# A change to a kernel

A Trainium2 kernel in raw Bass. Each change is traced through the code before it is run; then its result is given, and at the end why.

## The inputs

From the reference program:

~~~python
kernel_name = 'mk_perceiver_d2_seqx_r4_c3dc92'
~~~

The reference program's inputs, by name, type and shape:

~~~text
x: float32 [1, 128, 512]
ctx_2048: float32 [1, 12544, 512]
itok_BxS_0_1023: int32 [1, 128]
L0_xattn_W_kvc: float32 [512, 128]
L0_xattn_W_dq: float32 [512, 192]
L0_xattn_W_uq: float32 [192, 2048]
L0_xattn_W_qr: float32 [192, 1024]
L0_xattn_W_uk: float32 [128, 2048]
L0_xattn_W_kr: float32 [128, 64]
L0_xattn_W_uv: float32 [128, 2048]
L0_xattn_W_o: float32 [2048, 512]
L0_attn_proj_w: float32 [512, 512]
L0_attn_proj_b: float32 [512]
L0_attn_qkv_w: float32 [1536, 512]
L0_attn_qkv_b: float32 [1536]
L0_attn_attn_out_w: float32 [512, 512]
L0_attn_attn_out_b: float32 [512]
L0_attn_ln_g: float32 [512]
L0_attn_ln_b: float32 [512]
L0_attn_in_proj_w: float32 [2048, 512]
L0_attn_conv_w: float32 [1024, 4]
L0_attn_conv_b: float32 [1024]
L0_attn_x_proj_w: float32 [160, 1024]
L0_attn_dt_proj_w: float32 [1024, 128]
L0_attn_dt_proj_b: float32 [1024]
L0_attn_A_log: float32 [1024, 16]
L0_attn_D: float32 [1024]
L0_attn_out_proj_w: float32 [512, 1024]
L0_ffn_w1: float32 [1408, 512]
L0_ffn_w2: float32 [1408, 512]
L0_ffn_w3: float32 [512, 1408]
L1_xattn_wq: float32 [512, 512]
L1_xattn_bq: float32 [512]
L1_xattn_wkv: float32 [1024, 512]
L1_xattn_bkv: float32 [1024]
L1_xattn_wp: float32 [512, 512]
L1_xattn_bp: float32 [512]
L1_attn_wq_a: float32 [512, 384]
L1_attn_q_a_ln_w: float32 [384]
L1_attn_wq_b: float32 [384, 3072]
L1_attn_wkv_a: float32 [512, 192]
L1_attn_kv_a_ln_w: float32 [128]
L1_attn_wkv_b: float32 [128, 4096]
L1_attn_wo: float32 [2048, 512]
L1_ffn_router_w: float32 [32, 512]
L1_ffn_e_bias: float32 [32]
L1_ffn_W_gate: float32 [32, 512, 256]
L1_ffn_W_up: float32 [32, 512, 256]
L1_ffn_W_down: float32 [32, 256, 512]
L1_ffn_shared_gate: float32 [512, 512]
L1_ffn_shared_up: float32 [512, 512]
L1_ffn_shared_down: float32 [512, 512]
~~~

## The kernel

This version passes the check below. Parts that the changes do not touch are left out, as marked.

~~~python
from contextlib import ExitStack
import numpy as np
import concourse.bass as bass
from concourse import mybir
ALU = mybir.AluOpType
ACT = mybir.ActivationFunctionType
F32 = mybir.dt.float32
I32 = mybir.dt.int32
U32 = mybir.dt.uint32
F32R = mybir.dt.float32r
BF16 = mybir.dt.bfloat16
F16 = mybir.dt.float16
AX = mybir.AxisListType.X
P = 128
D = 512
KC = D // P
H = 16
LK = 12544
WIN = 9
TB = 8
NB = P // TB
WK = WIN * TB
FF = 1408
FM = FF // P
DI = 1024
DC = DI // P
# ... lines 27 to 41 stand in the diff
             kb=36736, s=42496, pT=32128, ocT=34176, ohT=38784)
L0A_W = dict(proj=21888, qkv=23936, ao=30080, inp=32128, xp=40320, dt=41600, out=42624, rows=46720)
L0A_T = dict(hT=16896, qkT=17408, v=18432, p=18944, pT=19968, cT=20992, ao=16896,
             u=17408, sz=18456, uc=19480, dl=20504, ud=21528, Bb=22552, Cb=24600, dA=26648,
# ... lines 46 to 54 stand in the diff
MOE_W = dict(ring=25344, router=41344, sg=41472, su=43520, sd=45568, eb=47616)
MOE_T = dict(msk=12288, big=13376, sm=15424, eg=16000, hh=16512, hT=17024, sgt=17536)
BIG = 48768
SLOT = 3072
SLOTS = 4
# ... lines 60 to 62 left out
        self.sem, self.names, self.n = sem, names, 0
        self.at = {name: i + 1 for i, name in enumerate(names)}
        assert len(self.at) == len(names)
    def done(self, name):
        assert self.names[self.n] == name, (self.names[self.n], name)
        self.n += 1
        return self.sem, 1
    def __getitem__(self, name):
        return self.sem, self.at[name]
PE_STEPS = [
# ... lines 73 to 79 stand in the diff
    "qn0 qa0 g1 g3 g5 g7 kb P0 PT0 oc oh0",
    "P1 wr0 z2 cs2 wr1 wr2 y_exp2 eA2 Bb2 Cb2 wt0 wt1 dA0 dA1 dA2 dA3 dA4 dA5 dA6 dA7 wt2",
    "e3",
    "wqT4",
    "qn5 kn5 v5 P5a P5b PT5 o5",
    "rt6 sg6"]
DVE_STEPS = [
    "idx xn0 xT0 qc0 qn0 qr0 qa0 g0 g2 g4 g6 g8 kc kr krT kb sub0 P0 PT0 oc oh0 x1",
# ... lines 88 to 94 stand in the diff
def build(nc, A, out):
    with ExitStack() as st:
        def sb(name, shape, dt=F32):
            return st.enter_context(nc.sbuf_tensor(name, shape, dt))
        def sem(name):
            return st.enter_context(nc.semaphore(name))
        big = sb("big", [P, BIG])
        base = nc.sbuf_base - 4 * BIG
# ... lines 103 to 116 stand in the diff
        cst = sb("cst", [P, 721])
        ones = sb("ones", [P, P])
        cols = sb("cols", [P, 204])
        sc = sb("sc", [P, 128])
# ... lines 121 to 126 left out
        pk = st.enter_context(nc.psum_tensor("pk", [P, 8, 512], F32))
        ident = cst[:, 0:128]
        ropeT = cst[:, 128:256]
        before = cst[:, 256:384]
        causal = cst[:, 384:512]
        ropet = cst[:, 512:640]
        same = cst[:, 640:712]
        jrow = cst[:, 712:721]
        def R(off, *shape, rows=P):
            n = 1
            for s in shape:
                n *= s
            v = big[0:rows, off:off + n]
            if len(shape) == 1:
                return v
            names = "abcd"[:len(shape)]
# ... lines 143 to 151 stand in the diff
        pool_s = Steps(sem("pool_steps"), POOL_STEPS)
# ... lines 153 to 157 left out
        gathered = sem("gathered")
# ... lines 159 to 186 stand in the diff
        hT_done = sem("expert_h_turned")
        hTc_done = sem("expert_hT_copied")
        dn_done = sem("expert_down_done")
        L = loads
        block = st.enter_context(nc.Block())
        @block.sync
        def _(sp):
            def load(dst, name, group):
                sp.dma_start(dst, A[name]).then_inc(L[group], 16)
            load(xres[:, :], "x", "x")
            load(cst[:, :], "cst", "cst")
            sp.dma_start(seg_i[:, 0:1], A["seg"].rearrange("a t -> t a")).then_inc(L["seg"], 16)
            sp.dma_start(seg_i[:, 1:1 + P], A["seg"].broadcast_to([P, P])).then_inc(L["seg"], 16)
# ... lines 200 to 213 left out
            sp.wait_ge(*dve_s["x1"])
            sp.dma_start(R(w["rows"], 4 * D), A["rows0"].broadcast_to([P, 4 * D])).then_inc(L["rows0"], 16)
# ... lines 216 to 222 left out
            sp.wait_ge(*dve_s["x2"])
            w = L1X_W
            load(R(w["wq"], 2048), "wq", "l1x_w")
# ... lines 226 to 248 stand in the diff
            load(R(w["kbv"], 2048), "kbv", "l1a_k")
            load(R(w["wo"], 8192), "wo5", "l1a_o")
            w = MOE_W
            load(R(w["router"], 128), "router", "shared")
# ... lines 253 to 255 left out
            sp.dma_start(R(w["eb"], NE), A["ebias"].broadcast_to([P, NE])).then_inc(L["shared"], 16)
            sp.wait_ge(*pe_s["qp5"])
            GU = 2 * 2 * P * KC
            moe = A["moe"]
            for s in range(SLOTS):
                sp.dma_start(R(MOE_W["ring"] + s * SLOT, GU), moe[s, :, 0:GU]).then_inc(L[f"gate_up{s}"], 16)
                sp.dma_start(R(MOE_W["ring"] + s * SLOT + GU, SLOT - GU), moe[s, :, GU:SLOT]).then_inc(L[f"down{s}"], 16)
            sp.wait_ge(*dve_s["x5"])
            sp.dma_start(R(MOE_T["msk"], 1088), A["moec"].broadcast_to([P, 1088])).then_inc(L["shared"], 16)
            with sp.Fori(1, NE // SLOTS) as i:
                for s in range(SLOTS):
                    weights = moe[bass.ds(i * SLOTS + s, 1)].rearrange("a p n -> (a p) n")
# ... lines 268 to 275 left out
        def _(pool):
# ... lines 277 to 297 left out
            for c in range(DC):
# ... lines 299 to 304 left out
                nc.gpsimd.tensor_tensor(R(t["dB"] + (c % 2) * 2048, NS, P),
                                        ud[:, c, :].unsqueeze(1).broadcast_to([P, NS, P]), Bb,
# ... lines 307 to 354 stand in the diff
        @block.tensor
        def _(pe):
            mm = nc.tensor.matmul
            def turn(dst, src, n=P):
                return nc.tensor.transpose(dst, src, ident[0:n, 0:n])
            def turn_x(k, bank, src=xn, name=None):
                pe.wait_ge(*dve_s[f"xn{k}"])
                for c in range(KC):
                    m = turn(pk[:, bank, c * P:(c + 1) * P], src[:, c * P:(c + 1) * P])
                m.then_inc(*pe_s.done(f"xT{k}"))
            def project_T(bank, w, x, cols_, kcs, m0=0):
                for m_ in range(cols_):
                    for c in range(kcs):
                        m = mm(pk[:, bank + m_ // 4, (m_ % 4) * P:(m_ % 4 + 1) * P],
                               w[:, c, (m0 + m_) * P:(m0 + m_ + 1) * P], x[:, c, :],
                               start=(c == 0), stop=(c == kcs - 1))
                return m
            def project(bank, w, x, n, kcs, n0=0, start=True, stop=True):
                for c in range(kcs):
                    m = mm(pk[:, bank, 0:n], x[:, c, :], w[:, c, n0:n0 + n],
                           start=(start and c == 0), stop=(stop and c == kcs - 1),
                           skip_group_check=not (start and stop))
                return m
# ... lines 378 to 497 left out
            pr = R(t["p"], 8, P)
# ... lines 499 to 502 left out
            pT = R(t["pT"], 8, P)
# ... lines 504 to 555 left out
            project_T(0, R(w["w1"], KC, FF), xT, FM, KC).then_inc(*pe_s.done("x13"))
            project_T(3, R(w["w2"], KC, FF), xT, FM, KC).then_inc(*pe_s.done("x23"))
            pe.wait_ge(*dve_s["h3"])
            pe.wait_ge(*act_s["wt2"])
            project(6, R(w["w3"], FM, D), R(t["h"], FM, P), D, FM).then_inc(*pe_s.done("y3"))
            w, t = L1X_W, L1X_T
            pe.wait_ge(*dve_s["wq4"])
            wq, wp = R(w["wq"], KC, D), R(w["wp"], KC, D)
            for c in range(KC):
                for m_ in range(KC):
                    m = turn(pk[:, c, m_ * P:(m_ + 1) * P], wq[:, m_, c * P:(c + 1) * P])
            m.then_inc(*pe_s.done("wqT4"))
            pe.wait_ge(*dve_s["x3"])
            for c in range(KC):
# ... lines 570 to 696 stand in the diff
            pe.wait_ge(L["l1a_q"], 64)
            project(1, R(w["qa"], KC, 384), xT, 384, KC).then_inc(*pe_s.done("ql5"))
            project(2, R(w["kva"], KC, 256), xT, 256, KC).then_inc(*pe_s.done("ckv5"))
            pe.wait_ge(*dve_s["ql5"])
            ql = R(t["ql"], 3, P)
# ... lines 702 to 706 left out
            turn(pk[:, 4, P:2 * P], R(t["kpe"], P)).then_inc(*pe_s.done("kT5"))
            pe.wait_ge(*dve_s["kT5"])
            qlT = R(t["qlT"], 3, P)
            project_T(0, R(w["qbn"], 3, 2048), qlT, H, 3).then_inc(*pe_s.done("qn5"))
# ... lines 711 to 728 left out
            pr = R(t["p"], H, P)
# ... lines 730 to 736 left out
            v, pT = R(t["v"], H, P), R(t["kn"], H, P)
# ... lines 738 to 757 left out
            def turn_h(e, s):
                hh = R(t["hh"] + (s % 2) * 256, 2, P)
# ... lines 760 to 799 left out
        def _(act):
            def copy(dst, src):
                return nc.scalar.activation(dst, src, ACT.Copy)
# ... lines 803 to 832 left out
            def ternary_round(k, n):
                wk = R(FFN_W[n], 5632)
                nc.scalar.activation(wk, wk, ACT.Identity, scale=sc[:, 112 + k:113 + k],
                                     bias=sc[:, 116:117]).then_inc(*act_s.done(f"wr{k}"))
# ... lines 837 to 862 left out
            for c in range(DC):
# ... lines 864 to 868 left out
                for s in range(NS):
                    m = nc.scalar.activation(dA[:, s, :], dl[:, c, :], ACT.Exp,
                                             scale=cols[:, 76 + c * NS + s:77 + c * NS + s])
# ... lines 872 to 875 left out
            nc.scalar.activation(e[:, 0:1024], pk[:, 0:2, :], ACT.Sigmoid)
# ... lines 877 to 958 stand in the diff
            two("v5", t["v"], 4).then_inc(*act_s.done("v5"))
            for k, half in enumerate("ab"):
                act.wait_ge(*dve_s["sub5" + half])
                p5 = R(t["p"] + 1024 * k, 1024)
                nc.scalar.activation(p5, p5, ACT.Exp, scale=float(192.0 ** -0.5)).then_inc(*act_s.done("P5" + half))
# ... lines 964 to 992 left out
        def _(dve):
            V = nc.vector
            n_chain = [0]
            def link(ins):
                n_chain[0] += 1
                ins.then_inc(dve_chain, 1)
                dve.wait_ge(dve_chain, n_chain[0])
            def step(ins, name):
                ins.then_inc(*dve_s.done(name))
                dve.wait_ge(*dve_s[name])
# ... lines 1003 to 1016 left out
            def bc(ap, *shape):
                return ap.broadcast_to(list(shape))
# ... lines 1019 to 1122 left out
            step(V.tensor_copy(R(t["pT"], 2, 512), pk[:, 0:2, :]), "PT1")
# ... lines 1124 to 1229 left out
            wq, wp = R(L1X_W["wq"], KC, D), R(L1X_W["wp"], KC, D)
# ... lines 1231 to 1238 left out
            dve.wait_ge(L["l1x_kv"], 32)
# ... lines 1240 to 1362 stand in the diff
            link(V.bn_aggr(sc[:, 8:10], bn[:, :]))
# ... lines 1364 to 1367 left out
            dve.wait_ge(L["l1a_k"], 48)
            ql, ckv = R(t["ql"], 384), R(t["ckv"], 256)
# ... lines 1370 to 1381 left out
            step(V.scalar_tensor_tensor(out=ql, in0=ql, scalar=rstd[:, 6:7], in1=R(t["rows"], 384), op0=ALU.mult, op1=ALU.mult), "ql5")
            link(V.scalar_tensor_tensor(out=ckv[:, 0:P], in0=ckv[:, 0:P], scalar=rstd[:, 7:8], in1=R(t["rows"] + 384, P), op0=ALU.mult, op1=ALU.mult))
# ... lines 1384 to 1493 left out
def kernel(**inputs):
    import concourse.bacc as bacc
    from concourse.bass_utils import run_bass_kernel_spmd as run
    I = {k: np.asarray(v) for k, v in inputs.items()}
# ... lines 1498 to 1506 left out
    same = (np.arange(P)[:, None] % TB == np.arange(WK)[None, :] % TB)
# ... lines 1508 to 1546 left out
    kb = I[p + "wkv_b"].reshape(P, H, 2 * P)
# ... lines 1548 to 1564 left out
    A = {k: nc.dram_tensor("in_" + k, v.shape, mybir.dt.from_np(v.dtype), kind="ExternalInput").ap() for k, v in a.items()}
# ... lines 1566 to 1569 left out
~~~

## The check

Each version is built for the chip and then run in the instruction-level simulator with its race detector on. The run must end, and the outputs must be finite and agree with the reference within bounds. A version can fail by a data race, a semaphore race, a deadlock, NaN or inf, wrong values, a read of memory that it has not written, or a refusal by the build. The simulator fills memory that was never written with NaN and refuses most reads of bytes that still belong to an earlier tile.

## Change 1, to the kernel above

~~~diff
--- before.py
+++ after.py
@@ -27,15 +27,13 @@
 NS = 16
 NE = 32
 CAP = 5
-TA, TBB = 4, 3
-STEP = (TA + TBB) * P
-STEPS = LK // STEP
-VW = 97
-VL = 65
+KB = 512
+BLOCKS = (LK + KB - 1) // KB
+KEYS = [min(KB, LK - b * KB) for b in range(BLOCKS)]
+TILES = [n // P for n in KEYS]
+NT = LK // P
 MAGIC = 12582912.0
 NEG = 1.0e30
-SPLITS = [[], [0, 1], [2, 3], [], [0], [1, 2], [3], []]
-SHIFT = 15
 L0X_W = dict(dq=0, uq=768, qr=4864, uk=8960, kr=11008, kvc=11136, uv=11648, wo=13696)
 L0X_T = dict(g=32128, gT=36736, g2=41344, qn=42496, qr=44544, qa=46592,
              kcT=768, kcb=8320, kr=1920, krT=3072, krm=4864, vm=6016, vneg=7168,
@@ -46,9 +44,10 @@
              dB=32128, h=36224, hc=38272)
 FFN_W = dict(w1=0, w2=5632, w3=11264)
 FFN_T = dict(t=16896, e=16896, h=18304)
-L1X_W = dict(raw_kv=33536, wq=42752, wp=44800, rows=46848, ctx=40704)
-L1X_T = dict(v=11264, vf=16696, p=17720, pT=21816, o=22840, m=24392, qf=11264, ql=11776)
-L1X_R = dict(k=0, qs=7168, qh=12288, wh=25344, wl=29440, chA=33536, clA=35584, chB=37632, clB=39168)
+L1X_W = dict(raw_kv=33536, wq=42752, wp=44800, rows=46848, raw=(19712, 21760))
+L1X_T = dict(wqT=8192, k=(0, 2048), v=(4096, 6144), kb=(8192, 10240), vb=(12288, 14336), p=(16384, 18432),
+             oT=20480, rec=20992, qT=23808, mx=41728)
+L1X_R = dict(wh=25344, wl=29440, ch=(33536, 35584), cl=(37632, 39680), mrow=24320, ones=24832, mh=24960)
 L1A_W = dict(qa=25344, qbn=26880, qbp=33024, kva=39168, kbk=0, kbv=2048, wo=4096)
 L1A_T = dict(ql=12288, qlT=12672, ckv=13056, kT=13312, kpe=13568, p=13696, qn=15744, qp=17792,
              kn=19840, v=21888, rows=23936)
@@ -73,7 +72,7 @@
     "xT0 q_latent0 q_nope0 q_rope0 q_abs0 g0 g1 g2 g3 g4 g5 g6 g7 g8 kc kr krT kb S0 PT0 oc oh0 y0",
     "xT1 h1 qk1 v1 S1 PT1 c1 ao1 xT2 u2 gam2 z2 dt2 bc2 dl2 B2 C2 ys0 ys1 ys2 ys3 ys4 ys5 ys6 ys7 y2",
     "xT3 x13 x23 y3",
-    "wqT4 wpT4 xT4 q4 oT4 y4",
+    "wqT4 wpT4 xT4 q4 m4 oq4 oT4 y4",
     "xT5 ql5 ckv5 qlT5 kT5 qn5 qp5 kn5 S5 v5 PT5 o5 y5",
     "xT6 rt6 sg6 su6 sd6 pos6"]
 ACT_STEPS = [
@@ -88,7 +87,7 @@
     "xn1 xT1 h1 qk1 v1 sub1 P1 PT1 c1 ao1 xn2 xT2 wsum2 gam2 u2 conv2 wc0 dtbc2 wc1 dlin2 sp2 delta2 ud2 Bb2 Cb2 "
     "hc0 hc1 hc2 hc3 hc4 hc5 hc6 hc7 y2s y2 wc2 x2",
     "xn3 xT3 wq4 h3 kv4 x3",
-    "wqT4 wpT4 xn4 xT4 q4 o4 oT4 x4",
+    "wqT4 wpT4 xn4 xT4 q4 xm4 m4 on4 o4 oT4 x4",
     "xn5 xT5 ql5 kpe5 kT5 qn5 qp5 kn5 sub5a sub5b v5 P5a P5b PT5 o5 x5",
     "xn6 xT6 sel6 sg6 x6"]
 POOL_STEPS = ["dB0 dB1 dB2 dB3 dB4 dB5 dB6 dB7"]
@@ -103,14 +102,13 @@
         def half_tensor(name, off, *shape):
             return nc.alloc_sbuf_tensor_at(name, [P, *shape], F32R, offset=base + 4 * off)
         r = L1X_R
-        k_stack = [half_tensor("k_stack_a", r["k"], 4, 2, TA * P),
-                   half_tensor("k_stack_b", r["k"] + 8 * TA * P, 4, 2, TBB * P)]
-        q_stack = half_tensor("q_stack", r["qs"], H, 2, P)
-        q_h = half_tensor("q_h", r["qh"], 4, P)
         wkv_h = half_tensor("wkv_h", r["wh"], KC, 2 * D)
         wkv_l = half_tensor("wkv_l", r["wl"], KC, 2 * D)
-        ctx_h = [half_tensor("ctx_h_a", r["chA"], KC, TA * P), half_tensor("ctx_h_b", r["chB"], KC, TBB * P)]
-        ctx_l = [half_tensor("ctx_l_a", r["clA"], KC, TA * P), half_tensor("ctx_l_b", r["clB"], KC, TBB * P)]
+        ctx_h = [half_tensor("ctx_h_a", r["ch"][0], KC, KB), half_tensor("ctx_h_b", r["ch"][1], KC, KB)]
+        ctx_l = [half_tensor("ctx_l_a", r["cl"][0], KC, KB), half_tensor("ctx_l_b", r["cl"][1], KC, KB)]
+        neg_max_rows = half_tensor("neg_max_rows", r["mrow"], 512)
+        ones_r = half_tensor("ones_r", r["ones"], P)
+        neg_max_h = half_tensor("neg_max_h", r["mh"], H)
         xres = sb("xres", [P, D])
         xn = sb("xn", [P, D])
         xT = sb("xT", [P, KC, P])
@@ -143,9 +141,16 @@
             return v.rearrange(f"p ({' '.join(names)}) -> p {' '.join(names)}",
                                **dict(zip(names, shape)))
         rows0 = R(L0A_W["rows"], 4 * D)
-        vs_parts = [R(L1X_T["v"], TA * H * VW // 2).bitcast(BF16).rearrange("p (a b c) -> p a b c", a=TA, b=H),
-                    R(L1X_T["v"] + TA * H * VW // 2, TBB * H * VW // 2).bitcast(BF16).rearrange("p (a b c) -> p a b c", a=TBB, b=H)]
-        pT_parts = R(L1X_T["pT"], 1024).bitcast(F16).rearrange("p (a b c d) -> p a b c d", a=2, b=2, c=4)
+        ctx_raw = [R(o, KC, KB) for o in L1X_W["raw"]]
+        k_new = [R(o, 4, KB) for o in L1X_T["k"]]
+        v_new = [R(o, 4, D) for o in L1X_T["v"]]
+        k_old = [R(o, 4, KB) for o in L1X_T["kb"]]
+        v_old = [R(o, 4, D) for o in L1X_T["vb"]]
+        p_T = [R(o, 4, 512) for o in L1X_T["p"]]
+        qT = R(L1X_T["qT"], 4, P)
+        peak = R(L1X_T["mx"], BLOCKS, H)
+        k_spill = nc.dram_tensor("k_spill", (BLOCKS, P, 4, KB), F32).ap()
+        v_spill = nc.dram_tensor("v_spill", (BLOCKS, P, 4, D), F32).ap()
         pe_s = Steps(sem("pe_steps"), PE_STEPS)
         act_s = Steps(sem("act_steps"), ACT_STEPS)
         dve_s = Steps(sem("dve_steps"), DVE_STEPS)
@@ -159,28 +164,33 @@
         gathered2 = sem("gathered2")
         loads = {n: sem("ld_" + n) for n in (
             "x cst seg l0x_a l0x_b l0x_c l0x_d l0x_o cols rows0 l0a_a l0a_b l0a_c l0a_d w1 w2 w3 l1x_w l1x_kv "
-            "ctx l1a_q l1a_k l1a_o shared gate_up0 gate_up1 gate_up2 gate_up3 down0 down1 down2 down3").split()}
+            "ctx0 ctx1 l1a_q l1a_k l1a_o shared gate_up0 gate_up1 gate_up2 gate_up3 down0 down1 down2 down3").split()}
         stored = sem("stored")
-        s_done = sem("scores_done")
-        k_done = sem("k_projected")
-        k_copied = sem("k_copied")
-        k_upper = sem("k_upper_written")
-        v_done = sem("v_projected")
-        v_copied = sem("values_copied")
-        v_split = sem("v_split")
         ctx_upper = sem("ctx_upper_written")
         ctx_split = sem("ctx_split")
-        pool_chain = sem("pool_chain")
+        proj_done = sem("keys_values_projected")
+        proj_copied = sem("keys_values_copied")
+        k_spilled = [sem("keys_spilled_even"), sem("keys_spilled_odd")]
+        v_spilled = [sem("values_spilled_even"), sem("values_spilled_odd")]
+        s_done = sem("scores_done")
+        max_done = sem("block_max_done")
+        k_back = [sem("keys_loaded_even"), sem("keys_loaded_odd")]
+        v_back = [sem("values_loaded_even"), sem("values_loaded_odd")]
+        st_done = sem("turned_scores_done")
         exp_done = sem("weights_done")
-        negm_done = sem("max_done")
-        corr_done = sem("correction_done")
-        t_done = sem("weights_turned")
-        t_upper = sem("turned_upper_written")
-        t_copied = sem("turned_split")
         pv_done = sem("values_summed")
-        o_scaled = sem("sum_scaled")
-        o_done = sem("sum_taken")
-        loop_chain = sem("loop_chain")
+        first_q = [8 * b for b in range(BLOCKS)]
+        PROJECTED = first_q[-1] + 4 + TILES[-1]
+        def quanta(b):
+            order = []
+            for g in range(4):
+                order.append(("k", g))
+                if g < TILES[b]:
+                    order.append(("v", g))
+            return order
+        def copied_after(b, what, g):
+            return first_q[b] + quanta(b).index((what, g)) + 1
+        first_t = [4 * b for b in range(BLOCKS)]
         gu_done = sem("gate_up_done")
         eg_done = sem("expert_exp_done")
         h_done = sem("expert_h_done")
@@ -226,23 +236,43 @@
             load(R(w["wp"], 2048), "wp", "l1x_w")
             load(R(w["raw_kv"], 4096), "wkv", "l1x_kv")
             sp.dma_start(R(w["rows"], 1024), A["rows4"].broadcast_to([P, 1024])).then_inc(L["l1x_kv"], 16)
-            raw = R(w["ctx"], KC, TA * P)
-            def ctx_tile(start, tiles):
-                sp.dma_start(raw[:, :, 0:tiles * P], A["ctxT"][:, :, bass.ds(start, tiles * P)]).then_inc(L["ctx"], 16)
-            ctx_tile(0, TA)
-            sp.wait_ge(ctx_split, 4)
-            ctx_tile(TA * P, TBB)
-            with sp.Fori(1, STEPS) as i:
-                sp.wait_ge(ctx_split, i * 8)
-                ctx_tile(i * STEP, TA)
-                sp.wait_ge(ctx_split, i * 8 + 4)
-                ctx_tile(i * STEP + TA * P, TBB)
-            sp.wait_ge(k_done, 8 * (STEPS - 1) + 8)
+            def ctx_block(b):
+                sp.dma_start(ctx_raw[b % 2][:, :, 0:KEYS[b]], A["ctxT"][:, :, b * KB:b * KB + KEYS[b]]).then_inc(L[f"ctx{b % 2}"], 16)
+            def spill(b):
+                n, nt = KEYS[b], TILES[b]
+                sp.wait_ge(proj_copied, copied_after(b, "k", 3))
+                sp.dma_start(k_spill[b, :, :, 0:n], k_new[b % 2][:, :, 0:n]).then_inc(k_spilled[b % 2], 16)
+                sp.wait_ge(proj_copied, copied_after(b, "v", nt - 1))
+                sp.dma_start(v_spill[b, :, 0:nt, :], v_new[b % 2][:, 0:nt, :]).then_inc(v_spilled[b % 2], 16)
+            def fetch(b):
+                n, nt = KEYS[b], TILES[b]
+                if b < 2:
+                    sp.wait_ge(*dve_s["q4"])
+                else:
+                    sp.wait_ge(st_done, first_t[b - 1])
+                sp.wait_ge(k_spilled[b % 2], 16 * (b // 2 + 1))
+                sp.dma_start(k_old[b % 2][:, :, 0:n], k_spill[b, :, :, 0:n]).then_inc(k_back[b % 2], 16)
+                if b >= 2:
+                    sp.wait_ge(pv_done, first_t[b - 1])
+                sp.wait_ge(v_spilled[b % 2], 16 * (b // 2 + 1))
+                sp.dma_start(v_old[b % 2][:, 0:nt, :], v_spill[b, :, 0:nt, :]).then_inc(v_back[b % 2], 16)
+            ctx_block(0)
+            ctx_block(1)
+            for b in range(BLOCKS):
+                if b + 2 < BLOCKS:
+                    sp.wait_ge(ctx_split, b + 1)
+                    ctx_block(b + 2)
+                spill(b)
+            fetch(0)
+            fetch(1)
+            sp.wait_ge(proj_done, PROJECTED)
             w = L1A_W
             load(R(w["qa"], 1536), "qa5", "l1a_q")
             load(R(w["kva"], 1024), "kva", "l1a_q")
             load(R(w["qbn"], 6144), "qbn", "l1a_q")
             load(R(w["qbp"], 6144), "qbp", "l1a_q")
+            for b in range(2, BLOCKS):
+                fetch(b)
             sp.wait_ge(*dve_s["x4"])
             sp.dma_start(R(L1A_T["rows"], D), A["rows5"].broadcast_to([P, D])).then_inc(L["l1a_k"], 16)
             load(R(w["kbk"], 2048), "kbk", "l1a_k")
@@ -307,48 +337,11 @@
                                         ALU.mult).then_inc(*pool_s.done(f"dB{c}"))
             inverse_root(3, 3)
             inverse_root(4, 4)
-            raw = R(L1X_W["ctx"], KC, TA * P)
-            tiles = (TA, TBB)
-            vf = R(L1X_T["vf"], 2, 512)
-            def ctx_lower(half, c, before_):
-                n = tiles[half] * P
-                pool.wait_ge(ctx_upper, before_ + 1)
-                nc.gpsimd.tensor_tensor(ctx_l[half][:, c, :], raw[:, c, 0:n], ctx_h[half][:, c, :].bitcast(F32),
-                                        ALU.subtract).then_inc(ctx_split, 1)
-            def v_parts(half, kt, buf, before_):
-                one = ones[:, 0:32].unsqueeze(1).broadcast_to([P, H, 32])
-                v3 = vs_parts[half][:, kt, :, :]
-                x = vf[:, buf, :].rearrange("p (h d) -> p h d", h=H)
-                pool.wait_ge(v_copied, before_ + 1)
-                nc.gpsimd.tensor_tensor(v3[:, :, 0:32], x, one, ALU.mult).then_inc(pool_chain, 1)
-                pool.wait_ge(pool_chain, before_ * 3 + 1)
-                nc.gpsimd.tensor_tensor(x, x, v3[:, :, 0:32], ALU.subtract).then_inc(pool_chain, 1)
-                pool.wait_ge(pool_chain, before_ * 3 + 2)
-                nc.gpsimd.tensor_tensor(v3[:, :, 33:65], x, one, ALU.mult).then_inc(pool_chain, 1)
-                pool.wait_ge(pool_chain, before_ * 3 + 3)
-                nc.gpsimd.tensor_tensor(v3[:, :, 65:97], x, v3[:, :, 33:65], ALU.subtract).then_inc(v_split, 1)
-            for c in range(KC):
-                ctx_lower(0, c, c)
-            for c in range(KC):
-                ctx_lower(1, c, 4 + c)
-            pool.wait_ge(*dve_s["q4"])
-            for g in range(4):
-                v_parts(0, g, g % 2, g)
-            def unit(u, i, last=False):
-                half, g = u // 4, u % 4
-                nxt = 1 - half
-                if not last:
-                    for c in SPLITS[u]:
-                        ctx_lower(half, c, i * 8 + (8 + 4 * half + c))
-                if not (last and half == 1) and g < tiles[nxt]:
-                    v_parts(nxt, g, u % 2, i * 7 + (4 + u if u < 4 else 3 + u))
-            unit(0, 0)
-            with pool.Fori(0, STEPS - 1) as i:
-                for u in range(1, 8):
-                    unit(u, i)
-                unit(0, i + 1)
-            for u in range(1, 8):
-                unit(u, STEPS - 1, last=True)
+            for b in range(BLOCKS):
+                n = KEYS[b]
+                pool.wait_ge(ctx_upper, b + 1)
+                nc.gpsimd.tensor_tensor(ctx_l[b % 2][:, :, 0:n], ctx_raw[b % 2][:, :, 0:n],
+                                        ctx_h[b % 2][:, :, 0:n].bitcast(F32), ALU.subtract).then_inc(ctx_split, 1)
             inverse_root(5, 5)
             inverse_root(6, 6, 2)
             inverse_root(7, 8)
@@ -570,127 +563,109 @@
                 for m_ in range(KC):
                     m = turn(pk[:, 4 + c, m_ * P:(m_ + 1) * P], wp[:, m_, c * P:(c + 1) * P])
             m.then_inc(*pe_s.done("wpT4"))
+            def project_keys(b, g):
+                n = KEYS[b]
+                i = copied_after(b, "k", g) - 1
+                if i >= 4:
+                    pe.wait_ge(proj_copied, i - 3)
+                gs = slice(g * P, (g + 1) * P)
+                for c in range(KC):
+                    for j, (a, x) in enumerate(((wkv_h, ctx_h), (wkv_l, ctx_h), (wkv_h, ctx_l))):
+                        m = mm(pk[:, 4 + i % 4, 0:n], a[:, c, gs], x[b % 2][:, c, 0:n],
+                               start=(c == 0 and j == 0), stop=(c == KC - 1 and j == 2))
+                m.then_inc(proj_done, 1)
+            def project_values(b, kt):
+                i = copied_after(b, "v", kt) - 1
+                if i >= 4:
+                    pe.wait_ge(proj_copied, i - 3)
+                ks = slice(kt * P, (kt + 1) * P)
+                for c in range(KC):
+                    for j, (x, a) in enumerate(((ctx_h, wkv_h), (ctx_h, wkv_l), (ctx_l, wkv_h))):
+                        m = mm(pk[:, 4 + i % 4, :], x[b % 2][:, c, ks], a[:, c, D:2 * D],
+                               start=(c == 0 and j == 0), stop=(c == KC - 1 and j == 2))
+                m.then_inc(proj_done, 1)
+            def scores(b, g):
+                n = KEYS[b]
+                pe.wait_ge(proj_copied, copied_after(b, "k", g))
+                if 4 * b + g:
+                    pe.wait_ge(max_done, 4 * b + g)
+                for j in range(4):
+                    r = slice(32 * j, 32 * j + 32)
+                    m = mm(pk[:, j, 0:n], qT[r, g, :], k_new[b % 2][r, g, 0:n], start=True, stop=True)
+                m.then_inc(s_done, 1)
+            def turned_scores(T):
+                b, kt = T // 4, T % 4
+                if kt == 0:
+                    pe.wait_ge(k_back[b % 2], 16 * (b // 2 + 1))
+                if T >= 1:
+                    pe.wait_ge(exp_done, 2 * T - 1)
+                for j in range(4):
+                    r = slice(32 * j, 32 * j + 32)
+                    mm(pk[:, (4 * T + j) % 6, :], ones_r[r, :], neg_max_rows[r, :], start=True, stop=False,
+                       skip_group_check=True)
+                for g in range(4):
+                    for j in range(4):
+                        r = slice(32 * j, 32 * j + 32)
+                        m = mm(pk[:, (4 * T + j) % 6, g * P:(g + 1) * P], k_old[b % 2][r, g, kt * P:(kt + 1) * P],
+                               qT[r, g, :], start=False, stop=(g == 3), skip_group_check=True)
+                m.then_inc(st_done, 1)
+            def weigh(T):
+                b, kt = T // 4, T % 4
+                if kt == 0:
+                    pe.wait_ge(v_back[b % 2], 16 * (b // 2 + 1))
+                pe.wait_ge(exp_done, 2 * T + 2)
+                for g in range(4):
+                    for j in range(4):
+                        h = 4 * g + j
+                        mm(pk[32 * j:32 * j + 32, 6, g * P:(g + 1) * P], v_old[b % 2][:, kt, 32 * h:32 * h + 32],
+                           p_T[T % 2][:, j, g * P:(g + 1) * P], start=(T == 0 and g == 0), stop=(T == NT - 1),
+                           skip_group_check=True)
+                for j in range(4):
+                    m = mm(pk[32 * j:32 * j + 32, 7, :], ones[:, 0:32], p_T[T % 2][:, j, :], start=(T == 0),
+                           stop=(T == NT - 1), skip_group_check=True)
+                m.then_inc(pv_done, 1)
+            def quantum(b, what, g):
+                (project_keys if what == "k" else project_values)(b, g)
             pe.wait_ge(*dve_s["wqT4"])
             pe.wait_ge(*act_s["wqT4"])
+            pe.wait_ge(*dve_s["wpT4"])
+            pe.wait_ge(*dve_s["kv4"])
+            pe.wait_ge(ctx_split, 1)
+            for what, g in quanta(0):
+                quantum(0, what, g)
             turn_x(4, 0)
             pe.wait_ge(*dve_s["xT4"])
-            pe.wait_ge(*dve_s["wpT4"])
-            project_T(1, R(t["p"], KC, D), xT, 4, KC).then_inc(*pe_s.done("q4"))
-            pr = (R(t["p"], 4, 512), R(t["p"] + 2048, 4, 512))
-            tiles = (TA, TBB)
-            def k_part(half, g, chunks=range(KC), bank=4):
-                n = tiles[half] * P
-                gs = slice(g * P, (g + 1) * P)
-                for c in chunks:
-                    for j, (a, b) in enumerate(((wkv_h, ctx_h), (wkv_l, ctx_h), (wkv_h, ctx_l))):
-                        m = mm(pk[:, bank, 0:n], a[:, c, gs], b[half][:, c, :],
-                               start=(c == 0 and j == 0), stop=(c == KC - 1 and j == 2))
-                if c == KC - 1:
-                    m.then_inc(k_done, 1)
-            def v_part(half, kt, bank=4):
-                ks = slice(kt * P, (kt + 1) * P)
-                for c in range(KC):
-                    for j, (a, b) in enumerate(((ctx_h, wkv_h), (ctx_h, wkv_l), (ctx_l, wkv_h))):
-                        m = mm(pk[:, bank, :], a[half][:, c, ks], b[:, c, D:2 * D],
-                               start=(c == 0 and j == 0), stop=(c == KC - 1 and j == 2))
-                m.then_inc(v_done, 1)
-            pe.wait_ge(ctx_split, 4)
+            project_T(1, R(t["wqT"], KC, D), xT, 4, KC).then_inc(*pe_s.done("q4"))
+            pe.wait_ge(*dve_s["q4"])
+            for b in range(1, BLOCKS):
+                pe.wait_ge(ctx_split, b + 1)
+                for what, g in quanta(b):
+                    quantum(b, what, g)
+                    if what == "k":
+                        scores(b - 1, g)
             for g in range(4):
-                k_part(0, g, bank=4 + g)
-            pe.wait_ge(*dve_s["q4"])
-            for kt in range(4):
-                v_part(0, kt, bank=kt)
-            def next_keys(u, i, chunks):
-                if u == 0:
-                    pe.wait_ge(ctx_split, i * 8 + 8)
-                if u == 4:
-                    pe.wait_ge(ctx_split, i * 8 + 12)
-                pe.wait_ge(v_copied, i * 7 + (4 + u if u < 4 else 3 + u))
-                pe.wait_ge(k_copied, i * 8 + (u + 4))
-                k_part(1 - u // 4, u % 4, chunks)
-            def unit(u, i, first=False, last=False, prev=None):
-                n_ = i * 8 + u
-                half, g = u // 4, u % 4
-                nt = tiles[half]
-                turn_w, weigh, pt = values(*(prev or (u, i)))
-                nxt = 1 - half
-                project_next = not (last and half == 1)
-                if project_next and u != 4:
-                    next_keys(u, i, (0, 1))
-                if not first:
-                    pe.wait_ge(exp_done, n_)
-                    turn_w(0)
-                    turn_w(1)
-                if project_next and u != 4:
-                    k_part(nxt, g, (2, 3))
-                if last and u == 4:
-                    pe.wait_ge(k_copied, n_ + 4)
-                for hh in range(4):
-                    for j in range(2):
-                        m = mm(pk[:, hh, 0:nt * P], q_stack[:, 4 * g + hh, j, :], k_stack[half][:, g, hh // 2, :],
-                               start=(j == 0), stop=(j == 1))
-                m.then_inc(s_done, 1)
-                if not first:
-                    if u == 1:
-                        pe.wait_ge(v_split, i * 7 + 4)
-                    if u == 5:
-                        pe.wait_ge(v_split, i * 7 + 7)
-                    weigh(0)
-                    turn_w(2)
-                    weigh(1)
-                    if pt == 4:
-                        turn_w(3)
-                if u == 3 and not last:
-                    next_keys(4, i, range(KC))
-                if project_next and g < tiles[nxt]:
-                    pe.wait_ge(k_copied, n_ + 5)
-                    v_part(nxt, g)
-                if not first:
-                    for kt in range(2, pt):
-                        weigh(kt)
-            def values(u, i):
-                pu = (u - 1) % 8
-                half, g = pu // 4, pu % 4
-                n_ = i * 8 + (u - 1)
-                tb = i * 28 + (4 * (u - 1) if u <= 4 else 16 + 3 * (u - 5))
-                def turn_w(kt):
-                    for hh in range(4):
-                        m = turn(pk[:, 6 + kt % 2, hh * P:(hh + 1) * P], pr[pu % 2][:, hh, kt * P:(kt + 1) * P])
-                    m.then_inc(t_done, 1)
-                def weigh(kt):
-                    pe.wait_ge(t_copied, tb + kt + 1)
-                    if kt == 0:
-                        pe.wait_ge(o_done, n_ + 1)
-                    for hh in range(4):
-                        for j, cols_ in enumerate((VW, VL)):
-                            m = mm(pk[:, 5, hh * VW:hh * VW + cols_], pT_parts[:, kt % 2, j, hh, :],
-                                   vs_parts[half][:, kt, 4 * g + hh, 0:cols_],
-                                   start=(kt == 0 and hh == 0 and j == 0), stop=(kt == tiles[half] - 1),
-                                   skip_group_check=True)
-                    if kt == tiles[half] - 1:
-                        m.then_inc(pv_done, 1)
-                return turn_w, weigh, tiles[half]
-            unit(0, 0, first=True)
-            with pe.Fori(0, STEPS - 1) as i:
-                for u in range(1, 8):
-                    unit(u, i)
-                unit(0, i + 1, prev=(8, i))
-            for u in range(1, 8):
-                unit(u, STEPS - 1, last=True)
-            turn_w, weigh, pt = values(8, STEPS - 1)
-            pe.wait_ge(exp_done, 8 * STEPS)
-            turn_w(0)
-            turn_w(1)
-            weigh(0)
-            turn_w(2)
-            weigh(1)
-            weigh(2)
+                scores(BLOCKS - 1, g)
+            pe.wait_ge(*dve_s["xm4"])
+            pe.wait_ge(proj_copied, PROJECTED)
+            for g in range(4):
+                m = turn(pk[:, 4, g * P:(g + 1) * P], xn[:, g * P:(g + 1) * P])
+            m.then_inc(*pe_s.done("m4"))
+            pe.wait_ge(*dve_s["m4"])
+            turned_scores(0)
+            for T in range(NT):
+                if T + 1 < NT:
+                    turned_scores(T + 1)
+                weigh(T)
+            pe.wait_ge(*dve_s["on4"])
+            for g in range(4):
+                m = turn(pk[:, 0, g * P:(g + 1) * P], R(t["oT"], 4, P)[:, g, :])
+            m.then_inc(*pe_s.done("oq4"))
             pe.wait_ge(*dve_s["o4"])
             for c in range(KC):
-                m = turn(pk[:, 0, c * P:(c + 1) * P], xn[:, c * P:(c + 1) * P])
+                m = turn(pk[:, 1, c * P:(c + 1) * P], xn[:, c * P:(c + 1) * P])
             m.then_inc(*pe_s.done("oT4"))
             pe.wait_ge(*dve_s["oT4"])
-            project(1, R(w["wq"], KC, D), xT, D, KC).then_inc(*pe_s.done("y4"))
+            project(2, R(w["wq"], KC, D), xT, D, KC).then_inc(*pe_s.done("y4"))
             w, t = L1A_W, L1A_T
             turn_x(5, 0)
             pe.wait_ge(*dve_s["xT5"])
@@ -877,82 +852,48 @@
             nc.scalar.activation(e[:, 1024:FF], pk[:, 2, 0:384], ACT.Sigmoid).then_inc(*act_s.done("e3"))
             t = L1X_T
             act.wait_ge(*pe_s["wqT4"])
-            copy(R(t["p"], 4, 512)[:, 2:4], pk[:, 2:4, :]).then_inc(*act_s.done("wqT4"))
+            copy(R(t["wqT"], 4, 512)[:, 2:4], pk[:, 2:4, :]).then_inc(*act_s.done("wqT4"))
             scale = float(32.0 ** -0.5)
-            pr = (R(t["p"], 4, 512), R(t["p"] + 2048, 4, 512))
-            tiles = (TA, TBB)
-            M = R(t["m"], 5, 16)
-            raw = R(L1X_W["ctx"], KC, TA * P)
-            vf = R(t["vf"], 2, 512)
-            def ctx_high(half, c):
-                nc.scalar.activation(ctx_h[half][:, c, :], raw[:, c, 0:tiles[half] * P], ACT.Copy).then_inc(ctx_upper, 1)
-            def k_high(half, g, before_, bank=4):
-                n = tiles[half] * P
-                act.wait_ge(k_done, before_ + 1)
-                for tile, r in ((0, slice(0, 64)), (1, slice(64, 128))):
-                    m = nc.scalar.activation(k_stack[half][r, g, tile, :], pk[r, bank, 0:n], ACT.Identity,
-                                             bias=cols[r, 72 + g:73 + g])
-                    m.then_inc(k_upper, 1)
-            def v_copy(buf, before_, same_buffer=False, bank=4):
-                act.wait_ge(v_done, before_ + 1)
-                if not isinstance(before_, int) or before_ >= 2:
-                    act.wait_ge(v_split, before_ if same_buffer else before_ - 1)
-                copy(vf[:, buf, :], pk[:, bank, :]).then_inc(v_copied, 1)
-            def turned(u, i, kt):
-                pu = (u - 1) % 8
-                tb = i * 28 + (4 * (u - 1) if u <= 4 else 16 + 3 * (u - 5))
-                if kt < tiles[pu // 4]:
-                    act.wait_ge(t_done, tb + kt + 1)
-                    copy(pT_parts[:, kt % 2, 0, :, :].rearrange("p a b -> p (a b)"), pk[:, 6 + kt % 2, :]).then_inc(t_upper, 1)
-            def unit(u, i, first=False, last=False, prev=None):
-                n_ = i * 8 + u
-                half, g = u // 4, u % 4
-                n = tiles[half] * P
-                if not first:
-                    turned(*(prev or (u, i)), 0)
-                    turned(*(prev or (u, i)), 1)
-                if not (last and half == 1):
-                    k_high(1 - half, g, n_ + 4)
-                if not first:
-                    turned(*(prev or (u, i)), 2)
-                    turned(*(prev or (u, i)), 3)
-                act.wait_ge(negm_done, n_ + 1)
-                nc.scalar.activation(M[:, 3, 4 * g:4 * g + 4], M[:, 2, 4 * g:4 * g + 4], ACT.Exp,
-                                     scale=scale).then_inc(corr_done, 1)
-                for hh in range(4):
-                    if hh == 2 and not (last and half == 1) and g < tiles[1 - half]:
-                        v_copy(u % 2, i * 7 + (4 + u if u < 4 else 3 + u), same_buffer=(u == 4))
-                    m = nc.scalar.activation(pr[u % 2][:, hh, 0:n], pk[:, hh, 0:n], ACT.Exp,
-                                             bias=M[:, 1, 4 * g + hh:4 * g + hh + 1], scale=scale)
-                m.then_inc(exp_done, 1)
-                if not last:
-                    for c in SPLITS[u]:
-                        if c == 0:
-                            act.wait_ge(L["ctx"], i * 32 + (48 + 16 * half))
-                            act.wait_ge(v_done, i * 7 + (4 if half == 0 else 7))
-                            act.wait_ge(k_done, i * 8 + (4 if half == 0 else 8))
-                        ctx_high(half, c)
-            act.wait_ge(L["ctx"], 16)
+            def ctx_high(b):
+                n = KEYS[b]
+                act.wait_ge(L[f"ctx{b % 2}"], 16 * (b // 2 + 1))
+                if b >= 2:
+                    act.wait_ge(proj_done, first_q[b - 1])
+                nc.scalar.activation(ctx_h[b % 2][:, :, 0:n], ctx_raw[b % 2][:, :, 0:n], ACT.Copy).then_inc(ctx_upper, 1)
+            def take(b, what, g):
+                i = copied_after(b, what, g) - 1
+                act.wait_ge(proj_done, i + 1)
+                if what == "k":
+                    if b >= 2 and g == 0:
+                        act.wait_ge(k_spilled[b % 2], 16 * (b // 2))
+                        act.wait_ge(s_done, 4 * (b - 1))
+                    n = KEYS[b]
+                    m = nc.scalar.activation(k_new[b % 2][:, g, 0:n], pk[:, 4 + i % 4, 0:n], ACT.Identity,
+                                             bias=cols[:, 72 + g:73 + g])
+                else:
+                    if b >= 2 and g == 0:
+                        act.wait_ge(v_spilled[b % 2], 16 * (b // 2))
+                    m = copy(v_new[b % 2][:, g, :], pk[:, 4 + i % 4, :])
+                m.then_inc(proj_copied, 1)
+            def weights(T):
+                act.wait_ge(st_done, T + 1)
+                if T >= 2:
+                    act.wait_ge(pv_done, T - 1)
+                for half in range(2):
+                    b0 = (4 * T + 2 * half) % 6
+                    nc.scalar.activation(p_T[T % 2][:, 2 * half:2 * half + 2, :], pk[:, b0:b0 + 2, :], ACT.Exp,
+                                         scale=scale).then_inc(exp_done, 1)
             act.wait_ge(*dve_s["kv4"])
-            for c in range(KC):
-                ctx_high(0, c)
-            act.wait_ge(L["ctx"], 32)
-            for c in range(KC):
-                ctx_high(1, c)
             act.wait_ge(L["cols"], 16)
-            for g in range(4):
-                k_high(0, g, g, bank=4 + g)
-            for kt in range(4):
-                v_copy(kt % 2, kt, bank=kt)
-            unit(0, 0, first=True)
-            with act.Fori(0, STEPS - 1) as i:
-                for u in range(1, 8):
-                    unit(u, i)
-                unit(0, i + 1, prev=(8, i))
-            for u in range(1, 8):
-                unit(u, STEPS - 1, last=True)
-            for kt in range(4):
-                turned(8, STEPS - 1, kt)
+            ctx_high(0)
+            ctx_high(1)
+            for b in range(BLOCKS):
+                for i, (what, g) in enumerate(quanta(b)):
+                    take(b, what, g)
+                    if i == 1 and b >= 1 and b + 1 < BLOCKS:
+                        ctx_high(b + 1)
+            for T in range(NT):
+                weights(T)
             t = L1A_T
             two("qn5", t["qn"], 0).then_inc(*act_s.done("qn5"))
             two("kn5", t["kn"], 0).then_inc(*act_s.done("kn5"))
@@ -1240,123 +1181,47 @@
             raw_kv = R(L1X_W["raw_kv"], KC, 2 * D)
             link(V.tensor_copy(wkv_h[:, :, :], raw_kv))
             step(V.tensor_tensor(wkv_l[:, :, :], raw_kv, wkv_h[:, :, :].bitcast(F32), ALU.subtract), "kv4")
-            V.memset(q_stack[:, :, :, :].rearrange("p a b c -> p (a b c)").bitcast(F32), 0.0)
-            V.memset(R(L1X_T["o"], H * VW), 0.0)
             dve.wait_ge(*pe_s["y3"])
             step(V.tensor_tensor(xres[:, :], pk[:, 6, :], xres[:, :], ALU.add), "x3")
             w, t = L1X_W, L1X_T
             wq, wp = R(w["wq"], KC, D), R(w["wp"], KC, D)
             dve.wait_ge(*pe_s["wqT4"])
-            step(V.tensor_copy(R(t["p"], 2, 512), pk[:, 0:2, :]), "wqT4")
+            step(V.tensor_copy(R(t["wqT"], 2, 512), pk[:, 0:2, :]), "wqT4")
             dve.wait_ge(*pe_s["wpT4"])
             step(V.tensor_copy(R(w["wq"], 4, 512), pk[:, 4:8, :]), "wpT4")
             layernorm(4, xres[:, :], xn[:, :], None)
             fake_quant([xn[:, :]], 16, "xn4")
             copy_xT(4, 0)
             dve.wait_ge(*pe_s["q4"])
-            qf, ql = R(t["qf"], 4, P), R(t["ql"], 4, P)
-            link(V.tensor_tensor(qf, pk[:, 1, :].rearrange("p (m t) -> p m t", m=4),
-                                 bc(cols[:, 68:72].unsqueeze(2), P, 4, P), ALU.add))
-            link(V.tensor_copy(q_h[:, :, :], qf))
-            link(V.tensor_tensor(ql, qf, q_h[:, :, :].bitcast(F32), ALU.subtract))
-            for hh in range(4):
-                src = slice(32 * hh, 32 * hh + 32)
-                for r0 in (32 * (hh % 2), 64 + 32 * (hh % 2)):
-                    for j, x in enumerate((q_h[src, :, :].bitcast(F32), ql[src, :, :])):
-                        m = V.tensor_copy(q_stack[r0:r0 + 32, hh:H:4, j, :], x)
-            link(m)
-            for vp in vs_parts:
-                for kt in range(vp.shape[1]):
-                    m = V.memset(vp[:, kt, :, 32:33].rearrange("p a b -> p (a b)"), 1.0)
-            link(m)
-            M = R(t["m"], 5, 16)
-            V.memset(M[:, 4, :], 0.0).then_inc(o_done, 1)
-            step(V.memset(M[:, 0, :], -3.0e38), "q4")
-            O = R(t["o"], H, VW)
-            scale = float(32.0 ** -0.5)
-            tiles = (TA, TBB)
-            def k_low(half, g, before_, bank=4):
-                n = tiles[half] * P
-                for tile, src, dst in ((0, slice(0, 64), slice(64, 128)), (1, slice(64, 128), slice(0, 64))):
-                    dve.wait_ge(k_upper, before_ * 2 + (1 + tile))
-                    m = V.scalar_tensor_tensor(out=k_stack[half][dst, g, tile, :], in0=pk[src, bank, 0:n],
-                                               scalar=cols[src, 72 + g:73 + g],
-                                               in1=k_stack[half][src, g, tile, :].bitcast(F32),
-                                               op0=ALU.add, op1=ALU.subtract)
-                m.then_inc(k_copied, 1)
-            for g in range(4):
-                k_low(0, g, g, bank=4 + g)
-            def unit(u, i, last=False, first=False, prev=None):
-                n_ = i * 8 + u
-                half, g = u // 4, u % 4
-                n = tiles[half] * P
-                h4 = slice(4 * g, 4 * g + 4)
-                nxt = 1 - half
-                project_next = not (last and half == 1)
-                if not first:
-                    turned_low(*(prev or (u, i)), 0)
-                    turned_low(*(prev or (u, i)), 1)
-                if project_next:
-                    k_low(nxt, g, n_ + 4)
-                dve.wait_ge(s_done, n_ + 1)
-                V.tensor_reduce(M[:, 4, h4], pk[:, 0:4, 0:n], AX, ALU.max).then_inc(loop_chain, 1)
-                dve.wait_ge(loop_chain, n_ * 4 + 1)
-                V.tensor_tensor(M[:, 4, h4], M[:, 4, h4], M[:, 0, h4], ALU.max).then_inc(loop_chain, 1)
-                dve.wait_ge(loop_chain, n_ * 4 + 2)
-                V.tensor_tensor(M[:, 2, h4], M[:, 0, h4], M[:, 4, h4], ALU.subtract).then_inc(loop_chain, 1)
-                V.tensor_scalar(M[:, 1, h4], M[:, 4, h4], -scale, SHIFT * float(np.log(2.0)), ALU.mult,
-                                ALU.add).then_inc(negm_done, 1)
-                dve.wait_ge(loop_chain, n_ * 4 + 3)
-                V.tensor_copy(M[:, 0, h4], M[:, 4, h4]).then_inc(loop_chain, 1)
-                dve.wait_ge(loop_chain, n_ * 4 + 4)
-                if not first:
-                    turned_low(*(prev or (u, i)), 2)
-                    turned_low(*(prev or (u, i)), 3)
-                if not first:
-                    scale_sum(*(prev or (u, i)))
-                    take_sum(*(prev or (u, i)))
-            def turned_low(u, i, kt):
-                pu = (u - 1) % 8
-                tb = i * 28 + (4 * (u - 1) if u <= 4 else 16 + 3 * (u - 5))
-                if kt < tiles[pu // 4]:
-                    dve.wait_ge(t_upper, tb + kt + 1)
-                    V.tensor_tensor(pT_parts[:, kt % 2, 1, :, :].rearrange("p a b -> p (a b)"), pk[:, 6 + kt % 2, :],
-                                    pT_parts[:, kt % 2, 0, :, :].rearrange("p a b -> p (a b)"),
-                                    ALU.subtract).then_inc(t_copied, 1)
-            def scale_sum(u, i):
-                g = (u - 1) % 4
-                h4 = slice(4 * g, 4 * g + 4)
-                dve.wait_ge(corr_done, i * 8 + u)
-                V.tensor_tensor(O[:, h4, :], O[:, h4, :], bc(M[:, 3, h4].unsqueeze(2), P, 4, VW), ALU.mult).then_inc(o_scaled, 1)
-            def take_sum(u, i):
-                g = (u - 1) % 4
-                h4 = slice(4 * g, 4 * g + 4)
-                dve.wait_ge(pv_done, i * 8 + u)
-                dve.wait_ge(o_scaled, i * 8 + u)
-                V.tensor_tensor(O[:, h4, :], pk[:, 5, 0:4 * VW].rearrange("p (h d) -> p h d", h=4), O[:, h4, :], ALU.add).then_inc(o_done, 1)
-            unit(0, 0, first=True)
-            with dve.Fori(0, STEPS - 1) as i:
-                for u in range(1, 8):
-                    unit(u, i)
-                unit(0, i + 1, prev=(8, i))
-            for u in range(1, 8):
-                unit(u, STEPS - 1, last=True)
-            for kt in range(4):
-                turned_low(8, STEPS - 1, kt)
-            scale_sum(8, STEPS - 1)
-            take_sum(8, STEPS - 1)
-            dve.wait_ge(o_done, 8 * STEPS + 1)
-            link(V.reciprocal(sc[:, 16:32], O[:, :, 32]))
-            link(V.tensor_tensor(O[:, :, 33:65], O[:, :, 33:65], O[:, :, 65:97], ALU.add))
-            link(V.tensor_tensor(O[:, :, 0:32], O[:, :, 0:32], O[:, :, 33:65], ALU.add))
-            link(V.tensor_tensor(xn[:, :].rearrange("p (h d) -> p h d", h=H), O[:, :, 0:32],
-                                 bc(sc[:, 16:32].unsqueeze(2), P, H, 32), ALU.mult))
-            link(V.tensor_tensor(xn[:, :], xn[:, :], R(w["rows"], D), ALU.add))
+            step(V.tensor_tensor(qT, pk[:, 1, :].rearrange("p (m t) -> p m t", m=4),
+                                 bc(cols[:, 68:72].unsqueeze(2), P, 4, P), ALU.add), "q4")
+            link(V.memset(xn[:, :], 0.0))
+            link(V.memset(ones_r[:, :].bitcast(F32), 1.0))
+            for b in range(BLOCKS):
+                for g in range(4):
+                    dve.wait_ge(s_done, 4 * b + g + 1)
+                    V.tensor_reduce(peak[:, b, 4 * g:4 * g + 4], pk[:, 0:4, 0:KEYS[b]], AX, ALU.max).then_inc(max_done, 1)
+            dve.wait_ge(max_done, 4 * BLOCKS)
+            link(V.tensor_reduce(sc[:, 16:32], peak.rearrange("p b h -> p h b"), AX, ALU.max))
+            link(V.tensor_scalar(sc[:, 32:48], sc[:, 16:32], -1.0, None, ALU.mult))
+            link(V.tensor_copy(neg_max_h[:, :], sc[:, 32:48]))
+            link(V.tensor_tensor(sc[:, 48:64], sc[:, 32:48], neg_max_h[:, :].bitcast(F32), ALU.subtract))
+            parts = xn[:, :].rearrange("p (g j r) -> p g j r", g=4, j=4)
+            link(V.tensor_copy(parts[:, :, :, 0], sc[:, 32:48].rearrange("p (g j) -> p g j", g=4)))
+            link(V.tensor_tensor(parts[:, :, :, 0], parts[:, :, :, 0], sc[:, 48:64].rearrange("p (g j) -> p g j", g=4), ALU.subtract))
+            step(V.tensor_copy(parts[:, :, :, 1], sc[:, 48:64].rearrange("p (g j) -> p g j", g=4)), "xm4")
+            dve.wait_ge(*pe_s["m4"])
+            step(V.tensor_copy(neg_max_rows[:, :], pk[:, 4, :]), "m4")
+            dve.wait_ge(pv_done, NT)
+            link(V.reciprocal(R(t["rec"], 512), pk[:, 7, :]))
+            step(V.tensor_tensor(R(t["oT"], 512), pk[:, 6, :], R(t["rec"], 512), ALU.mult), "on4")
+            dve.wait_ge(*pe_s["oq4"])
+            link(V.tensor_tensor(xn[:, :], pk[:, 0, :], R(w["rows"], D), ALU.add))
             fake_quant([xn[:, :]], 32, "o4")
             dve.wait_ge(*pe_s["oT4"])
-            step(V.tensor_copy(xT[:, :, :].rearrange("p a b -> p (a b)"), pk[:, 0, :]), "oT4")
+            step(V.tensor_copy(xT[:, :, :].rearrange("p a b -> p (a b)"), pk[:, 1, :]), "oT4")
             dve.wait_ge(*pe_s["y4"])
-            link(V.tensor_tensor(xres[:, :], pk[:, 1, :], xres[:, :], ALU.add))
+            link(V.tensor_tensor(xres[:, :], pk[:, 2, :], xres[:, :], ALU.add))
             step(V.tensor_tensor(xres[:, :], xres[:, :], R(w["rows"] + D, D), ALU.add), "x4")
             w, t = L1A_W, L1A_T
             link(V.bn_stats(bn[:, :], xres[:, :]))
~~~

### Trace

1. The hunks, in order.
- Constants: `KB`, `BLOCKS`, `KEYS`, `TILES`, `NT`.
- Offset tables: new `L1X_W`, `L1X_T`, `L1X_R`.
- Step lists: PE gains m4 and oq4; DVE gains xm4, m4 and on4.
- Float32r tensors: double-buffered `ctx_h`/`ctx_l`, plus `neg_max_rows`, `ones_r`, `neg_max_h`.
- Views and DRAM: `k_new`, `v_new`, `k_old`, `v_old`, `p_T`, `qT`, `peak`, `k_spill`, `v_spill`.
- Semaphores: projection, spill, reload, max, score and weight counts.
- SP: context loads, spills, fetches, L1A loads moved.
- Pool: one subtraction per block.
- PE: projection with scores in banks 4-7 and 0-3, then turned scores in banks 0-5 and sums in 6 and 7.
- ACT: casts, evacuations, exp. DVE: q, maxima, normalisation.

2. Shapes. `BLOCKS` = (12544+511)//512 = 25. `KEYS[24]` = 256 and `TILES[24]` = 2. `NT` = 98. T = 95 gives block 23, tile 3; T = 96 and 97 give block 24, tiles 0 and 1. Full blocks have 8 quanta, the last has k0 v0 k1 v1 k2 k3 = 6, so `PROJECTED` = 192+4+2 = 198. The counts agree.

3. Space in words. k_new 0-4096, v_new 4096-8192, k_old 8192-12288, v_old 12288-16384, p_T 16384-20480, raw 19712-23808, qT 23808-24320, rows of maxima to 24832, ones to 24960, `neg_max_h` to 24976, wh/wl 25344-33536, ch 33536-37632, cl 37632-41728, peak 41728-42128, wq from 42752. Overlaps to test: wqT with k_old[0], p_T[1] and oT/rec with raw, raw_kv with ch, and all of these with FFN data.

4. Does an early context load hit live FFN data? FFN `h` is 18304 + 11*128 = 19712, exactly where raw starts. The load follows `sp.wait_ge(*dve_s["x2"])`. k_new over w1 is written by ACT after `proj_done`, which PE raises after y3; the Trainium skill's TensorE page says matmuls complete in program order. wqT over w2 waits for wqT4, also after x23. ch over raw_kv waits for kv4. These close.

5. Can the context ring be overwritten early? `ctx_block(2)` into raw[0] waits `ctx_split` 1, and Pool's block 0 itself waited `ctx_upper` 1, so both readers are done. `ctx_high(2)` runs in ACT's block 1 and waits `proj_done` 8: block 0 is wholly projected. Pool's write of ctx_l[0] for b=2 waits `ctx_upper` 3, which follows that. `ctx_high(24)` runs at b=23 and waits 8*23 = 184. Each ctx semaphore has one load in flight, since the next waits for a split that needed the former.

6. Do projection banks collide? i=0..3 use banks 4..7 after wpT4 and wqT4 have been copied. i=4 waits `proj_copied` 1; i=197 waits 194, so quantum 193 is copied and bank 5 is free. Scores go to banks 0-3, first after q4, each waiting for the preceding `max_done`. Row tile j always writes bank j, so different row tiles never share a bank.

7. Could k_new or v_new be rewritten before a spill? `take(2, "k", 0)` waits `k_spilled[0]` 16 and `s_done` 4: block 0 is spilled and scored. b=24 waits 192 = 12 earlier even spills, and `s_done` 92 = blocks 0..22. v has only the spill as reader and waits likewise. Consecutive spills on one semaphore are ordered through this ACT wait and `proj_copied`, so no partial counts mix.

8. Is there a cycle at startup or mid-run? PE needs `ctx_split` 1, for which ACT needs wqT4, kv4, cols and the loads, and Pool must first pass `inverse_root(4, 4)`, which needs DVE's `layernorm(4)`. DVE's q4 follows PE's block 0, whose evacuations are ACT's alone. SP issues `ctx_block(b+2)` before `spill(b)`, and `take(b+2)` needs that spill, which needs only block b. ACT's `ctx_high(b+1)` needs a load issued at SP iteration b-1. No cycle forms.

9. Fetches. `fetch(0)` waits q4, so wqT has been read, and `k_spilled` 16 orders the DRAM write before its read. `fetch(b)` for b≥2 waits `st_done` 4(b-1), all uses through block b-2, and `pv_done` 4(b-1) for values. Turned score 4b precedes weigh 4b-1, but the key fetch needs `st_done` 4(b-1), its spill and the prior value fetch, which waits `pv_done` 4(b-2). The last reads cover 256 keys and 2 tiles, exactly what was spilled. One fetch is in flight per semaphore.

10. Moved L1A loads wait `proj_done` 198. They cover 25344-40192: wh, wl, ch and part of cl, all last read by PE. Peak at 41728 and the rows of maxima below 25344 are untouched.

11. Turned-score banks. T=0 uses 0-3. T=1 uses 4,5,0,1 after `exp_done` 1 (banks 0,1 read). T=2 uses 2-5 after 3. T=3 uses 0-3 after 5. T=97: 388%6=4 gives 4,5,0,1 after 193, with the preceding second half in 2,3. ACT's b0 is always 0, 2 or 4, so its two banks match. p_T waits `pv_done` T-1 for T≥2, hence weigh T-2.

12. Accumulation bits. The ones matmul has start=True over 512 columns, then keys add with start=False. In bank 6, start is at T=0, g=0 per column quadrant; by the skill's PSUM page that clears only that quadrant's bits, so g=1..3 overwrite on clear bits and later T add. Bank 7 writes all 512 columns first. Column tiles may share a bank.

13. Are the maxima placed properly? Head h=4g+j lies at xn column 128g+32j with its low part next to it, other columns zero. Transposing puts them at row 32j, column block g, and 32 rows of ones sum high and low. The split `a-(a-h)` returns the float32r value exactly. Both operands are float32r, and `ones_r` is memset before xm4. Exponents stay at or near 0 and below, and the peak key gives about 1, so sums cannot vanish.

14. The tail: `rec` and `oT` follow `pv_done` 98; bank 0 is free since every exp fed a weigh. Transposed columns are 128g+32j+d, the head order wanted. Each VectorE instruction has at most one PSUM input. Step names match the lists in order.

15. `sc[:, 16:64]` is scratch whose other users are partly left out; the printed live columns are 8-9 and 112 up. Nothing printed contradicts it.

16. Forecast: no fault was found. The riskiest access is PE rewriting banks 0-5 while ACT evaluates, closed by `pe.wait_ge(exp_done, 2 * T - 1)`; next is reuse of k_new, closed by the spill and `s_done` waits. A pass is expected.

Verdict before the run: it passes the check (chance of passing: 83 in 100).

### Result

The version passed the check. It also gave the right result on a Trainium2 chip.

## Why change 1 passed

A near version failed with a data race:

~~~text
PsumBankConflict: PSUM bank conflict (core 0): PE WRITE(pk) and the earlier PE WRITE(pk) both use PSUM bank 0, partitions 0-31, and nothing orders them: the earlier instruction is PE instruction #3567 and engine PE is only synchronized with PE instructions through #3550. PSUM collision: two Tensor Engine matmuls from different row tiles (stationary operands at SBUF partitions 0 and 64, tiling mode 32x128) write the same PSUM bank quadrant (partitions 0-127 and 0-127) without ordering. The PE array runs different row tiles of one tiling mode concurrently; on trn2 this is NRT error 1004 (PSUM_COLLISION) at 4 or more fp32 columns per matmul and silently wrong sums at 1-2 columns.
[cut]
~~~

From that version to this one:

~~~diff
--- before.py
+++ after.py
@@ -598,5 +598,5 @@
                 if kt == 0:
                     pe.wait_ge(k_back[b % 2], 16 * (b // 2 + 1))
-                if T >= 2:
+                if T >= 1:
                     pe.wait_ge(exp_done, 2 * T - 1)
                 for j in range(4):
~~~

The tightest place is `turned_scores(T)`, which writes banks `(4 * T + j) % 6` and is issued one step ahead of `weigh`. T=0 puts row tiles j=0..3 into banks 0..3; T=1 puts them into banks 4, 5, 0 and 1. Bank 0 therefore passes from the tile at partition 0 to the tile at partition 64, and bank 1 from partition 32 to partition 96.

`if T >= 1:` with `pe.wait_ge(exp_done, 2 * T - 1)` makes T=1 wait for `exp_done` 1. ACT raises that after its own `act.wait_ge(st_done, T + 1)`, so all of T=0's matmuls have completed and banks 0 and 1 have been read.

The near version had `if T >= 2:`, so T=1 had no such wait. Its message names two PE writes to bank 0 with stationary operands at partitions 0 and 64: very likely T=0, j=0 against T=1, j=2. The same missing wait would let PE overwrite scores that ACT had not yet read; the message does not report that.

The rule comes from the message, and the Trainium skill's PSUM page agrees: different row tiles must not access one bank at the same time, and software must order them. This version also gave the right result on the chip.

The trace in hindsight. The forecast was right. Step 11 decided it: T=1 in banks 4, 5, 0, 1 after `exp_done` 1, and the last check, T=97 after 193, both recount correctly. Step 16 named the right line but only the hazard of PE against ACT; the near run reported PE against PE, between row tiles. Step 6 tested row tiles only for `scores`, where tile j keeps bank j; in `turned_scores` the tile of a bank changes with T, and no step asked about that. The same wait closes both. Step 15 rested partly on left-out uses of `sc`, and the passing result shows no harm there on the runs made.

To carry over. When row-tiled matmuls rotate through PSUM banks, check at the first reuse of each bank that a wait proves the other row tile's earlier matmuls complete, as well as that the reader has finished.
